# A change to a kernel

A Trainium2 kernel in Tile. Each change is traced through the code before it is run; then its result is given, and at the end why.

## The inputs

From the reference program:

~~~python
kernel_name = 'mk_flamingo_gated_d2_seqx_r4_b9f3e1'
~~~

The reference program's inputs, by name, type and shape:

~~~text
x: float32 [32, 112, 256]
ctx_512: float32 [32, 375, 128]
g_xattn: float32 [2]
g_ffn: float32 [2]
L0_xattn_Wq: float32 [256, 256]
L0_xattn_bq: float32 [256]
L0_xattn_Wk: float32 [128, 256]
L0_xattn_bk: float32 [256]
L0_xattn_Wv: float32 [128, 256]
L0_xattn_bv: float32 [256]
L0_xattn_Wo: float32 [256, 256]
L0_xattn_bo: float32 [256]
L0_ffn_wf: float32 [256, 256]
L0_ffn_uf: float32 [256, 256]
L0_ffn_bf: float32 [256]
L0_ffn_wi: float32 [256, 256]
L0_ffn_ui: float32 [256, 256]
L0_ffn_bi: float32 [256]
L0_ffn_wc: float32 [256, 256]
L0_ffn_uc: float32 [256, 256]
L0_ffn_bc: float32 [256]
L0_ffn_wo: float32 [256, 256]
L0_ffn_uo: float32 [256, 256]
L0_ffn_bo: float32 [256]
L0_ffn_in_c: float32 [256]
L1_xattn_Wq: float32 [256, 1024]
L1_xattn_Wk: float32 [128, 1024]
L1_xattn_Wv: float32 [128, 1024]
L1_xattn_Wo: float32 [1024, 256]
L1_xattn_bo: float32 [256]
L1_ffn_centroids: float32 [64, 256]
L1_ffn_expert_biases: float32 [64]
L1_ffn_Ws_up: float32 [256, 128]
L1_ffn_Ws_down: float32 [128, 256]
L1_ffn_W_up: float32 [64, 256, 128]
L1_ffn_W_down: float32 [64, 128, 256]
~~~

## The kernel

This version passes the check below. Parts that the changes do not touch are left out, as marked.

~~~python
from collections import deque
from contextlib import ExitStack
import concourse.bass as bass
import concourse.tile as tile
from concourse import mybir
from concourse._compat import with_exitstack
from concourse.masks import make_identity
F32 = mybir.dt.float32
F32R = mybir.dt.float32r
BF = mybir.dt.bfloat16
I32 = mybir.dt.int32
AF = mybir.ActivationFunctionType
ALU = mybir.AluOpType
AX = mybir.AxisListType
ET = mybir.EngineType
PSUM = bass.MemoryType.PSUM
DRAM = bass.MemoryType.DRAM
B, S, D = 32, 112, 256
LKV, LKP, DC = 375, 376, 128
NH = 16
KC, NKC = 125, 3
G = 4
NG = B // G
GT = G * S
INNER = 1024
E, F, TOPK = 64, 128, 8
EPS = 1e-5
MAGIC = 0x5F3759DF
REPLACED = -3.0e38
XR, C_W, C_POS, C_TOK = 273, 256, 264, 272
RS = B * S + 128
NT = (B * S * TOPK - E) // 128 + E
NONE = float(1 << 20)
WHY = "built on the chip from counts of at most 3584 rows"
C_BQ, C_BK, C_BV, C_INC, C_BG = 0, 2, 4, 6, 8
R_BO0, R_BOF, R_BO1, R_EB, R_G = 0, 256, 512, 768, 832
NROW = 836
@with_exitstack
def flamingo_kernel(ctx: ExitStack, tc: tile.TileContext, a: dict, out: bass.AP):
    nc = tc.nc
    const = ctx.enter_context(tc.tile_pool(name="const", bufs=1))
    small = ctx.enter_context(tc.tile_pool(name="small", bufs=4))
    dram = ctx.enter_context(tc.tile_pool(name="dram", bufs=1, space=DRAM))
    ident = const.tile([128, 128], F32, tag="ident", name="ident")
    make_identity(nc, ident)
    cols = const.tile([128, 14], F32, tag="cols", name="cols")
    nc.sync.dma_start(cols, a["cols"])
    rows = const.tile([S, NROW], F32, tag="rows", name="rows")
    nc.sync.dma_start(rows, a["rows"].partition_broadcast(S))
    tg = const.tile([S, 4], F32, tag="tg", name="tg")
    nc.scalar.activation(tg, rows[:, R_G : R_G + 4], AF.Tanh)
    xd = dram.tile([B, S, D], F32, tag="xd", name="xd")
    x2d = dram.tile([B, S, D], F32, tag="x2d", name="x2d")
    def inverse_std(var, n, tag):
        v = small.tile([S, n], F32, tag="rs_v", name=f"rs_v_{tag}")
        y = small.tile([S, n], F32, tag="rs_y", name=f"rs_y_{tag}")
        t = small.tile([S, n], F32, tag="rs_t", name=f"rs_t_{tag}")
        nc.vector.tensor_scalar(v, var, EPS, None, ALU.add)
        nc.vector.tensor_scalar(t.bitcast(I32), v.bitcast(I32), 1, None, ALU.logical_shift_right)
        nc.vector.tensor_scalar(y.bitcast(I32), t.bitcast(I32), -1, MAGIC, ALU.mult, ALU.add)
        for _ in range(3):
            nc.vector.tensor_tensor(t, y, y, ALU.mult)
            nc.vector.scalar_tensor_tensor(t, t, -0.5, v, ALU.mult, ALU.mult)
            nc.vector.scalar_tensor_tensor(y, t, 1.5, y, ALU.add, ALU.mult)
        return y
    def row_stats(x4, tag):
        mv = small.tile([S, G, 2], F32, tag="mv", name=f"mv_{tag}")
        for j in range(G):
            st = small.tile([S, 6], F32, tag="bn", name=f"bn_{tag}_{j}")
            nc.vector.bn_stats(st, x4[:, j, :])
            nc.vector.bn_aggr(mv[:, j, :], st)
            yield
        rstd = inverse_std(mv[:, :, 1], G, tag)
        yield
        return mv, rstd
    def split(hi, lo, src, scale=None):
        if scale is None:
            nc.scalar.copy(hi, src)
            nc.vector.tensor_tensor(lo, src, hi.bitcast(F32), ALU.subtract)
        else:
            nc.scalar.activation(hi, src, AF.Copy, scale=scale)
            nc.vector.scalar_tensor_tensor(lo, src, scale, hi.bitcast(F32), ALU.mult, ALU.subtract)
    def iota(t, pattern, up=0):
        nc.gpsimd.iota(t, pattern=pattern, base=0, channel_multiplier=up,
                       allow_small_or_imprecise_dtypes=True)
    cent = const.tile([128, 2, E], F32, tag="cent", name="cent")
    nc.sync.dma_start(cent, a["centT"].rearrange("(c p) e -> p c e", p=128))
    line = const.tile([128, 128], F32, tag="line", name="line")
    iota(line, [[1, 128]])
    part = const.tile([128, 1], F32, tag="part", name="part")
    iota(part, [[0, 1]], 1)
    before = const.tile([S, S], BF, tag="before", name="before")
    nc.vector.tensor_scalar(before, line[:S, :S], part[:S], None, ALU.is_gt)
    ones = const.tile([128, 128], F32, tag="ones", name="ones")
    nc.vector.memset(ones, 1.0)
    onesb = const.tile([S, S], BF, tag="onesb", name="onesb")
    nc.vector.memset(onesb, 1.0)
    tok0 = const.tile([S, G], F32, tag="tok0", name="tok0")
    iota(tok0, [[S * TOPK, G]], TOPK)
    first_row = const.tile([1, E], F32, tag="first_row", name="first_row")
    iota(first_row, [[RS, E]])
    xbuf = dram.tile([E * RS + 128, XR], F32, tag="xbuf", name="xbuf")
    ybuf = dram.tile([B * S * TOPK, D], F32, tag="ybuf", name="ybuf")
    xTd = dram.tile([NG, 128, 2, GT], F32, tag="xTd", name="xTd")
    pad = const.tile([128, XR], F32, tag="pad", name="pad")
# ... lines 106 to 109 left out
    def scatter(group, *args, **kw):
        ins = nc.gpsimd.indirect_dma_start(*args, **kw).ins
        tc.declare_no_dep(ins, group=group, reason="each row is written once")
        tc.add_to_no_dep_group(group, ins)
    def route(g, x4, pool, psum):
        mv, rstd = yield from row_stats(x4, f"e{g}")
        row = pool.tile([S, G, XR], F32, tag="row", name=f"row_{g}", bufs=2)
# ... lines 117 to 122 left out
        xT = pool.tile([128, 2, GT], F32, tag="xTe", name=f"xTe_{g}")
# ... lines 124 to 139 left out
        biased = pool.tile([S, G, E], F32, tag="biased", name=f"biased_{g}")
        rest = pool.tile([S, G, E], F32, tag="rest", name=f"rest_{g}")
        aff = pool.tile([S, G, E], F32, tag="aff", name=f"aff_{g}")
        mask = pool.tile([S, G, E], BF, tag="mask", name=f"mask_{g}")
# ... lines 144 to 148 left out
        for j in range(G):
            top = small.tile([S, TOPK], F32, tag="top", name=f"top_{g}_{j}")
# ... lines 151 to 161 left out
        nc.tensor.matmul(pr, before, mask, start=False, stop=False, **kw)
# ... lines 163 to 168 left out
        slot = pool.tile([S, G, E], F32, tag="rest", name=f"slot_{g}")
# ... lines 170 to 175 left out
        routing["next"] = small.tile([1, E], F32, tag="next", name=f"next_{g}")
        nc.vector.tensor_copy(routing["next"], pc)
# ... lines 178 to 180 left out
        w = pool.tile([S, G, TOPK], F32, tag="w", name=f"w_{g}")
        for j in range(G):
            for k in range(TOPK):
                junk = small.tile([S, E], F32, tag="junk", name=f"junk_{g}_{j}_{k}", bufs=2)
# ... lines 185 to 193 left out
        tot = small.tile([S, G], F32, tag="wtot", name=f"wtot_{g}")
# ... lines 195 to 201 left out
        pos = pool.tile([S, G, TOPK], I32, tag="pos", name=f"pos_{g}", bufs=2)
# ... lines 203 to 214 left out
    xTd0 = dram.tile([B, 128, 2, S], F32, tag="xTd0", name="xTd0")
    kd = [dram.tile([2, D, LKP], F32, tag=f"kd{i}", name=f"kd{i}") for i in range(2)]
    qd = [dram.tile([2, D, GT], F32, tag=f"qd{i}", name=f"qd{i}") for i in range(2)]
    def layer0(cfin):
        with ExitStack() as ph:
            wp = ph.enter_context(tc.tile_pool(name="w0", bufs=1))
            pool = ph.enter_context(tc.tile_pool(name="a0", bufs=2))
            ps_s = ph.enter_context(tc.tile_pool(name="ps_s0", bufs=3, space=PSUM))
            ps_t = ph.enter_context(tc.tile_pool(name="ps_t0", bufs=2, space=PSUM))
            ps_m = ph.enter_context(tc.tile_pool(name="ps_m0", bufs=2, space=PSUM))
            ps_g = ph.enter_context(tc.tile_pool(name="ps_g", bufs=1, space=PSUM))
            def psum(shape, name):
                return ps_m.tile(shape, F32, tag="m", name=name)
            x4s = {}
            def load_x(g):
                x4s[g] = pool.tile([S, G, D], F32, tag="x4", name=f"x4_{g}", bufs=3)
                nc.sync.dma_start(x4s[g], a["x"][g * G : (g + 1) * G].rearrange("b s d -> s b d"))
            raws = {}
            def load_context(b):
                raws[b] = pool.tile([DC, LKP], F32, tag="raw", name=f"raw0_{b}")
                nc.sync.dma_start(raws[b], a["ctxT"][:, b, :])
            load_x(0)
            load_context(0)
            def weights(name, n, width, split_up):
                raw = wp.tile([128, n, width], F32, tag=name, name=f"{name}_raw")
                nc.sync.dma_start(raw, a[name].rearrange("(c p) m -> p c m", p=128))
                if not split_up:
                    return raw
                parts = [wp.tile([128, n, width], F32R, tag=f"{name}{i}", name=f"{name}_{i}") for i in range(2)]
                split(parts[0], parts[1], raw)
                return parts
# ... lines 246 to 249 left out
            sel = wp.tile([8, 2, 128], F32, tag="sel", name="sel")
# ... lines 251 to 254 left out
            hcols = wp.tile([128, 14], F32, tag="hcols", name="hcols")
            nc.vector.tensor_scalar(hcols, cols, 0.5, None, ALU.mult)
            qcols = wp.tile([128, 2], F32, tag="qcols", name="qcols")
            nc.vector.tensor_scalar(qcols, cols[:, C_BQ : C_BQ + 2], 0.25, None, ALU.mult)
            gbo = wp.tile([S, D], F32, tag="gbo0", name="gbo0")
            pb = psum([S, D], "pb")
            for c in range(2):
                bv = wp.tile([128, S], F32, tag=f"bv{c}", name=f"bv{c}")
# ... lines 263 to 265 left out
                nc.tensor.matmul(pb, bv, wo[:, c, :], start=(c == 0), stop=(c == 1))
            nc.vector.tensor_tensor(gbo, pb, rows[:, R_BO0 : R_BO0 + D], ALU.add)
            nc.vector.tensor_scalar(gbo, gbo, tg[:, 0:1], None, ALU.mult)
            fill = deque()
            def step(n=1):
                for _ in range(n):
                    while fill:
                        try:
                            next(fill[0])
                            break
                        except StopIteration:
                            fill.popleft()
            stacks, vs, qstacks = {}, {}, {}
            def stack(t, hi, lo, parts):
                for r in range(2):
                    for s, part in enumerate(parts):
                        src = (hi, lo)[part].rearrange("(j r d) n -> r d j n", r=2, d=16)[r]
                        p0 = 64 * r + 16 * s
                        (nc.sync, nc.scalar)[0].dma_start(t[p0 : p0 + 16].bitcast(F32), src)
            def keys_values(b):
                raw = raws.pop(b)
                cT = [pool.tile([DC, LKP], F32R, tag=f"cT{i}", name=f"c0T{i}_{b}") for i in range(2)]
                nc.gpsimd.tensor_copy(cT[0], raw)
                nc.gpsimd.tensor_tensor(cT[1], raw, cT[0].bitcast(F32), ALU.subtract)
                yield
                k = pool.tile([128, 2, LKP], F32, tag="k", name=f"k_{b}", bufs=1)
                kk = [pool.tile([128, 2, LKP], F32R, tag=f"k{i}", name=f"k{i}_{b}", bufs=1) for i in range(2)]
                for c in range(2):
                    pk = psum([128, LKP], f"pk_{b}_{c}")
                    for i, (u, v) in enumerate(((0, 0), (0, 1), (1, 0))):
                        nc.tensor.matmul(
                            pk, wk[u][:, 0, c * 128 : (c + 1) * 128], cT[v],
                            start=(i == 0), stop=(i == 2),
                        )
                    nc.scalar.activation(
                        k[:, c, :], pk, AF.Identity, bias=cols[:, C_BK + c : C_BK + c + 1]
                    )
                    yield
                nc.gpsimd.tensor_copy(kk[0], k)
                nc.gpsimd.tensor_tensor(kk[1], k, kk[0].bitcast(F32), ALU.subtract)
                for i in range(2):
                    nc.sync.dma_start(
                        kd[i][b % 2].rearrange("(c p) n -> p c n", p=128), kk[i].bitcast(F32)
                    )
                t = pool.tile([128, 8, LKP], F32R, tag="kstack", name=f"kstack_{b}")
                stack(t, kd[0][b % 2], kd[1][b % 2], (0, 1, 0))
                stacks[b] = t
                yield
                v_ = pool.tile([KC, NKC, D], F32, tag="v", name=f"v_{b}")
                for kc in range(NKC):
                    pv = psum([KC, D], f"pv_{b}_{kc}")
                    for i, (u, v) in enumerate(((0, 0), (0, 1), (1, 0))):
                        nc.tensor.matmul(
                            pv, cT[u][:, kc * KC : (kc + 1) * KC], wv[v][:, 0, :],
                            start=(i == 0), stop=(i == 2),
                        )
                    nc.scalar.copy(v_[:, kc, :], pv)
                    yield
                vs[b] = v_
            def queries(g):
                x4 = x4s[g]
                mv, rstd = yield from row_stats(x4, f"q{g}")
                xn = pool.tile([S, G, D], F32, tag="xn", name=f"xn0_{g}", bufs=1)
                for j in range(G):
                    nc.gpsimd.tensor_scalar(
                        xn[:, j, :], x4[:, j, :], mv[:, j, 0:1], rstd[:, j : j + 1],
                        ALU.subtract, ALU.mult,
                    )
                    yield
                nc.gpsimd.tensor_tensor(x4, x4, gbo.unsqueeze(1).to_broadcast([S, G, D]), ALU.add)
                xT = [pool.tile([128, 2, GT], F32R, tag=f"xT{i}", name=f"x0T{i}_{g}", bufs=1) for i in range(2)]
                for c in range(2):
                    pt = psum([128, GT], f"ptq_{g}_{c}")
                    for j in range(G):
                        nc.tensor.transpose(
                            pt[:, j * S : (j + 1) * S], xn[:, j, c * 128 : (c + 1) * 128],
                            ident[:S, :S],
                        )
                    split(xT[0][:, c, :], xT[1][:, c, :], pt)
                    yield
                q = pool.tile([128, 2, GT], F32, tag="k", name=f"q_{g}", bufs=1)
                qq = [pool.tile([128, 2, GT], F32R, tag=f"k{i}", name=f"q{i}_{g}", bufs=1) for i in range(2)]
                for c in range(2):
                    pq = psum([128, GT], f"pq0_{g}_{c}")
                    n = 0
                    for u, v in ((0, 0), (0, 1), (1, 0)):
                        for kc in range(2):
                            nc.tensor.matmul(
                                pq, wq[u][:, kc, c * 128 : (c + 1) * 128], xT[v][:, kc, :],
                                start=(n == 0), stop=(n == 5),
                            )
                            n += 1
                    nc.scalar.activation(
                        q[:, c, :], pq, AF.Identity, bias=qcols[:, c : c + 1], scale=0.25
                    )
                    yield
                nc.gpsimd.tensor_copy(qq[0], q)
                nc.gpsimd.tensor_tensor(qq[1], q, qq[0].bitcast(F32), ALU.subtract)
                for i in range(2):
                    nc.sync.dma_start(
                        qd[i][g % 2].rearrange("(c p) n -> p c n", p=128), qq[i].bitcast(F32)
                    )
                t = pool.tile([128, 8, GT], F32R, tag="qstack", name=f"qstack_{g}")
                stack(t, qd[0][g % 2], qd[1][g % 2], (0, 0, 1))
                qstacks[g] = t
                yield
            state = wp.tile([128, 2, S], F32, tag="c0", name="c0")
# ... lines 373 to 378 left out
            def recur(t0):
                mv = small.tile([S, 2, 2], F32, tag="mvr", name=f"mvr_{t0}")
                for j in range(2):
                    st = small.tile([S, 6], F32, tag="bn", name=f"bnr_{t0}_{j}")
                    nc.vector.bn_stats(st, x4s[t0 // G][:, (t0 + j) % G, :])
                    nc.vector.bn_aggr(mv[:, j, :], st)
                    yield
                rstd = inverse_std(mv[:, :, 1], 2, f"r{t0}")
                yield
                xn = pool.tile([S, 2, D], F32, tag="xnr", name=f"xnr_{t0}")
                xT = pool.tile([128, 2, 2, S], F32, tag="xTr", name=f"xTr_{t0}")
                pt = psum([128, 2, 2, S], f"ptr_{t0}")
                for j in range(2):
                    nc.gpsimd.tensor_scalar(
# ... lines 393 to 403 left out
                for j in range(2):
                    t = t0 + j
                    c = rec["c"]
                    new = pool.tile([128, 2, S], F32, tag="c", name=f"c_{t}")
                    for m in range(2):
                        pg = ps_g.tile([128, 3, S], F32, tag="g", name=f"pg_{t}_{m}")
# ... lines 410 to 425 left out
                        gates = pool.tile([128, 3, S], F32, tag="gates", name=f"gates_{t}_{m}")
# ... lines 427 to 444 left out
            class Item:
                def __init__(self, n):
                    self.n, self.b, self.half = n, n // 2, n % 2
                    self.e = pool.tile([S, 8, LKP], F32, tag="e", name=f"e_{n}")
                    self.nmax = small.tile([S, 8], F32, tag="nmax", name=f"nmax0_{n}")
                    self.tot = small.tile([S, 8], F32, tag="tot", name=f"tot0_{n}")
                    self.pT = pool.tile([KC, NKC, 2, GT], F32, tag="pT", name=f"p0T_{n}")
                def scores(self, j):
                    h = 8 * self.half + j
                    r = slice(64 * (h % 2), 64 * (h % 2) + 48)
                    ps = ps_s.tile([S, LKP], F32, tag="s", name=f"ps0_{self.n}_{j}")
                    t = slice(self.b % G * S, (self.b % G + 1) * S)
                    nc.tensor.matmul(
                        ps, qstacks[self.b // G][r, h // 2, t], stacks[self.b][r, h // 2, :],
                        start=True, stop=True,
                    )
                    nc.vector.tensor_reduce(
                        self.nmax[:, j : j + 1], ps[:, :LKV], AX.X, ALU.max, negate=True
                    )
                    nc.scalar.activation(
                        self.e[:, j, :LKV], ps[:, :LKV], AF.Exp,
                        bias=self.nmax[:, j : j + 1], accum_out=self.tot[:, j : j + 1],
                    )
                def transpose(self, hq, kc):
                    pt = ps_t.tile([KC, GT], F32, tag="t", name=f"pt0_{self.n}_{hq}_{kc}")
                    for j in range(4):
                        nc.tensor.transpose(
                            pt[:, j * S : (j + 1) * S],
                            self.e[:, 4 * hq + j, kc * KC : (kc + 1) * KC], ident[:S, :S],
                        )
                    if (hq * NKC + kc) % 2:
                        nc.scalar.copy(self.pT[:, kc, hq, :], pt)
                    else:
                        nc.vector.tensor_copy(self.pT[:, kc, hq, :], pt)
                def inverse(self):
                    inv = small.tile([S, 8], F32, tag="inv", name=f"inv0_{self.n}")
                    nc.vector.reciprocal(inv, self.tot)
                    pi = psum([8, S], f"pi_{self.n}")
                    nc.tensor.transpose(pi, inv, ident[:S, :S])
                    iT = small.tile([8, S], F32, tag="iT", name=f"iT_{self.n}")
                    nc.vector.tensor_copy(iT, pi)
                    pb = psum([128, 2, S], f"pb_{self.n}")
                    for x in range(2):
                        nc.tensor.matmul(pb[:, x, :], sel[:, x, :], iT, start=True, stop=True)
                    self.invB = pool.tile([128, 2, S], F32, tag="invB", name=f"invB_{self.n}")
                    nc.scalar.copy(self.invB, pb)
                def attend(self):
                    v = vs[self.b]
                    pu = psum([128, 2, S], f"pu0_{self.n}")
                    for kc in range(NKC):
                        for i in range(4):
                            f = 128 * self.half + 32 * i
                            nc.tensor.matmul(
                                pu[32 * i : 32 * i + 32], v[:, kc, f : f + 32],
                                self.pT[:, kc, i // 2, (i % 2) * 2 * S : (i % 2 + 1) * 2 * S],
                                start=(kc == 0), stop=(kc == NKC - 1),
                            )
                    if self.half == 0:
                        os_[self.b] = pool.tile([128, 2, S], F32, tag="o", name=f"o_{self.b}")
                    nc.vector.tensor_tensor(self.invB, pu, self.invB, ALU.mult)
                    nc.vector.tensor_tensor(
                        os_[self.b][:, self.half, :], self.invB[:, 0, :], self.invB[:, 1, :], ALU.add
                    )
                def output(self):
                    if self.half == 0:
                        return
                    b, o = self.b, os_.pop(self.b)
                    po = psum([S, D], f"po0_{b}")
                    for c in range(2):
                        nc.tensor.matmul(po, o[:, c, :], wo[:, c, :], start=(c == 0), stop=(c == 1))
                    xb = x4s[b // G][:, b % G, :]
                    nc.vector.scalar_tensor_tensor(xb, po, tg[:, 0:1], xb, ALU.mult, ALU.add)
                    nc.sync.dma_start(xd[b], xb)
                    if b % 2:
                        fill.append(recur(b - 1))
            for _ in queries(0):
                pass
            load_context(1)
            for _ in keys_values(0):
                pass
            N = 2 * B
# ... lines 526 to 528 left out
            for n in range(N):
                it, prev = items[n], items.pop(n - 1, None)
                b = it.b
                if n % 2 == 0:
                    if b + 2 < B:
                        load_context(b + 2)
                    if b + 1 < B:
                        fill.appendleft(keys_values(b + 1))
                    if b % G == 0 and b + G < B:
                        load_x(b // G + 1)
                    if b % G == 1 and b + G < B:
                        fill.append(queries(b // G + 1))
                nx = None
                if n + 1 < N:
                    if n % 2:
                        while b + 1 not in vs or (b + 1) // G not in qstacks:
                            step()
                    nx = items[n + 1] = Item(n + 1)
                k = 0
                for hq in range(2):
                    for kc in range(NKC):
                        it.transpose(hq, kc)
                        if nx:
                            for _ in range(2 if k < 4 else 1):
                                nx.scores(k)
                                k += 1
                        if hq == 0 and kc == 0 and prev:
                            prev.output()
                        if hq == 0 and kc == 1:
                            it.inverse()
                        step(1)
                it.attend()
                step(1)
            items[N - 1].output()
            while fill:
                step()
            nc.vector.tensor_copy(cfin, rec["c"])
    def recurrence_output(g, pool, psum, w, x4):
        wot, cterm = w
        xT = pool.tile([128, G, 2, S], F32, tag="xn", name=f"xTo_{g}", bufs=1)
        nc.sync.dma_start(xT, xTd0[g * G : (g + 1) * G].rearrange("b p c s -> p b c s"))
        for j in range(G):
            po = psum([S, D], f"ph_{g}_{j}")
            for k in range(2):
                nc.tensor.matmul(po, xT[:, j, k, :], wot[:, k, :], start=(k == 0), stop=(k == 1))
            h = pool.tile([S, D], F32, tag="h0", name=f"h0_{g}_{j}", bufs=1)
            nc.vector.tensor_tensor(h, po, cterm, ALU.add)
            nc.scalar.activation(h, h, AF.Tanh)
            nc.vector.scalar_tensor_tensor(
                x4[:, j, :], h, tg[:, 2:3], x4[:, j, :], ALU.mult, ALU.add
            )
            yield
    qkd = [dram.tile([4, 128, 2, G, DC], F32, tag=f"qkd{i}", name=f"qkd{i}") for i in range(2)]
    def fold_weights(pool, wvo):
        with ExitStack() as ph:
            wp = ph.enter_context(tc.tile_pool(name="w1", bufs=1))
            ps = ph.enter_context(tc.tile_pool(name="ps_f", bufs=3, space=PSUM))
            wt = {}
            for name, n in (("wq1T", D), ("wk1T", DC), ("wv1T", DC), ("wo1", D)):
                wt[name] = wp.tile([128, 8, n], F32, tag=name, name=name)
                nc.sync.dma_start(wt[name], a[name].rearrange("(c p) m -> p c m", p=128))
            for hg in range(4):
                qk = [wp.tile([128, 2, G, DC], F32R, tag=f"qk{i}", name=f"qk{i}_{hg}", bufs=2) for i in range(2)]
                for odd in range(2):
                    pa = ps.tile([128, 2, 2, DC], F32, tag="f", name=f"pqk_{hg}_{odd}")
# ... lines 594 to 604 left out
            for h4 in range(4):
                for odd in range(2):
                    pa = ps.tile([128, 2, D], F32, tag="f", name=f"pvo_{h4}_{odd}")
# ... lines 608 to 615 left out
    def attention1(cfin):
        with ExitStack() as ph:
            wp = ph.enter_context(tc.tile_pool(name="wvo", bufs=1))
            wvo = [wp.tile([128, NH, D], F32R, tag=f"wvo{i}", name=f"wvo{i}") for i in range(2)]
            gbo = wp.tile([S, D], F32, tag="gbo", name="gbo")
            nc.vector.tensor_scalar(gbo, rows[:, R_BO1 : R_BO1 + D], tg[:, 1:2], None, ALU.mult)
            wot = wp.tile([128, 2, D], F32, tag="wot", name="wot")
            nc.sync.dma_start(wot, a["wot"].rearrange("(c p) m -> p c m", p=128))
            fold_weights(wp, wvo)
            pool = ph.enter_context(tc.tile_pool(name="a1", bufs=2))
            rpool = ph.enter_context(tc.tile_pool(name="route", bufs=1))
            ps_s = ph.enter_context(tc.tile_pool(name="ps_s", bufs=3, space=PSUM))
            ps_t = ph.enter_context(tc.tile_pool(name="ps_t", bufs=2, space=PSUM))
            ps_m = ph.enter_context(tc.tile_pool(name="ps_m", bufs=1, space=PSUM))
            ps_o = ph.enter_context(tc.tile_pool(name="ps_o", bufs=1, space=PSUM))
            def psum_t(shape, name):
                return ps_t.tile(shape, F32, tag="t", name=name)
            fill = deque()
            def step(n=1):
                for _ in range(n):
                    while fill:
                        try:
                            next(fill[0])
                            break
                        except StopIteration:
                            fill.popleft()
            xgs, xTs, cts, qks, qs = {}, {}, {}, {}, {}
            def context(b):
                raw = pool.tile([DC, LKP], F32, tag="rawT", name=f"rawT_{b}")
                nc.sync.dma_start(raw, a["ctxT"][:, b, :])
                rawn = pool.tile([KC, NKC, DC], F32, tag="rawN", name=f"rawN_{b}")
                nc.sync.dma_start(rawn, a["ctx"][b].rearrange("(c p) d -> p c d", p=KC))
                cT = [pool.tile([DC, LKP], F32R, tag=f"cT{i}", name=f"cT{i}_{b}", bufs=6) for i in range(2)]
                cN = [pool.tile([KC, NKC, DC], F32R, tag=f"cN{i}", name=f"cN{i}_{b}", bufs=6) for i in range(2)]
                for t, r in ((cT, raw), (cN, rawn)):
                    nc.gpsimd.tensor_copy(t[0], r)
                    nc.gpsimd.tensor_tensor(t[1], r, t[0].bitcast(F32), ALU.subtract)
                cts[b] = (cT, cN)
            def load_x(g):
                xgs[g] = pool.tile([S, G, D], F32, tag="xg", name=f"xg_{g}")
                nc.sync.dma_start(xgs[g], xd[g * G : (g + 1) * G].rearrange("b s d -> s b d"))
            def prepare(g):
# ... lines 658 to 660 left out
                xn = pool.tile([S, G, D], F32, tag="xn", name=f"xn_{g}", bufs=1)
# ... lines 662 to 670 left out
                xT = [pool.tile([128, 2, GT], F32R, tag=f"xT{i}", name=f"xT{i}_{g}") for i in range(2)]
# ... lines 672 to 681 left out
            def load_qk(k):
                qks[k] = [pool.tile([128, 2, G, DC], F32R, tag=f"qk{i}", name=f"qk{i}_{k}") for i in range(2)]
                for i in range(2):
                    nc.sync.dma_start(qks[k][i].bitcast(F32), qkd[i][k % 4])
            def queries(k, j):
                w, xT = qks[k], xTs[k // 4]
                pq = ps_m.tile([128, GT], F32, tag="m", name=f"pq_{k}_{j}")
                n = 0
                for u, v in ((0, 0), (0, 1), (1, 0)):
                    for c in range(2):
                        nc.tensor.matmul(
                            pq, w[u][:, c, j, :], xT[v][:, c, :], start=(n == 0), stop=(n == 5)
                        )
                        n += 1
                q = [pool.tile([128, GT], F32R, tag=f"q{i}", name=f"q{i}_{k}_{j}", bufs=7) for i in range(2)]
                split(q[0], q[1], pq)
                qs[k, j] = q
            po = {}
            class Item:
                def __init__(self, n):
                    self.n, self.k, self.b4 = n, n // 4, n % 4
                    self.g, self.hg = n // 16, n // 4 % 4
                    self.b = self.g * G + self.b4
                    self.p = pool.tile([S, G, LKP], F32, tag="p", name=f"p_{n}")
                    self.nmax = small.tile([S, 4], F32, tag="nmax", name=f"nmax_{n}")
                    self.tot = small.tile([S, 4], F32, tag="tot", name=f"tot_{n}")
                    self.inv = small.tile([S, 4], F32, tag="inv", name=f"inv_{n}")
                    self.pT = {}
                def scores(self, j):
                    cT, q = cts[self.b][0], qs[self.k, j]
                    ps = ps_s.tile([S, LKP], F32, tag="s", name=f"ps_{self.n}_{j}")
                    t = slice(self.b4 * S, (self.b4 + 1) * S)
                    for i, (u, v) in enumerate(((0, 0), (0, 1), (1, 0))):
                        nc.tensor.matmul(ps, q[u][:, t], cT[v], start=(i == 0), stop=(i == 2))
                    nc.vector.tensor_reduce(
                        self.nmax[:, j : j + 1], ps[:, :LKV], AX.X, ALU.max, negate=True
                    )
                    nc.scalar.activation(
                        self.p[:, j, :LKV], ps[:, :LKV], AF.Exp,
                        bias=self.nmax[:, j : j + 1], accum_out=self.tot[:, j : j + 1],
                    )
                def normalise(self, j0):
                    js = slice(j0, j0 + 2)
                    nc.vector.reciprocal(self.inv[:, js], self.tot[:, js])
                    nc.vector.tensor_scalar(
                        self.p[:, j0, :LKV], self.p[:, j0, :LKV], self.inv[:, j0 : j0 + 1],
                        None, ALU.mult,
                    )
                    j1 = j0 + 1
                    nc.scalar.activation(
                        self.p[:, j1, :LKV], self.p[:, j1, :LKV], AF.Copy,
                        scale=self.inv[:, j1 : j1 + 1],
                    )
                def transpose(self, kc):
                    pt = psum_t([KC, GT], f"pt_{self.n}_{kc}")
                    for j in range(4):
                        nc.tensor.transpose(
                            pt[:, j * S : (j + 1) * S], self.p[:, j, kc * KC : (kc + 1) * KC],
                            ident[:S, :S],
                        )
                    pT = [pool.tile([KC, GT], F32R, tag=f"pT{i}", name=f"pT{i}_{self.n}_{kc}", bufs=4) for i in range(2)]
                    split(pT[0], pT[1], pt)
                    self.pT[kc] = pT
                def attend(self, kc):
                    if kc == 0:
                        self.pu = ps_m.tile([128, GT], F32, tag="m", name=f"pu_{self.n}")
                    cN, pT = cts[self.b][1], self.pT[kc]
                    for i, (u, v) in enumerate(((0, 0), (1, 0), (0, 1))):
                        nc.tensor.matmul(
                            self.pu, cN[u][:, kc, :], pT[v],
                            start=(kc == 0 and i == 0), stop=(kc == 2 and i == 2),
                        )
                    if kc == 2:
                        self.u = [pool.tile([128, GT], F32R, tag=f"u{i}", name=f"u{i}_{self.n}") for i in range(2)]
                        split(self.u[0], self.u[1], self.pu)
                def output(self):
                    if self.hg == 0 and self.b4 % 2 == 0:
                        po[self.b4 // 2] = ps_o.tile(
                            [S, 2, D], F32, tag=f"o{self.b4 // 2}", name=f"po_{self.n}"
                        )
                    o = po[self.b4 // 2][:, self.b4 % 2, :]
                    for i, (u, v) in enumerate(((0, 0), (0, 1), (1, 0))):
                        for j in range(4):
                            nc.tensor.matmul(
                                o, self.u[u][:, j * S : (j + 1) * S], wvo[v][:, 4 * self.hg + j, :],
                                start=(self.hg == 0 and self.b4 % 2 == 0 and i == 0 and j == 0),
                                stop=(self.hg == 3 and self.b4 % 2 == 1 and i == 2 and j == 3),
                                skip_group_check=True,
                            )
                    if self.hg == 3:
                        xb = xgs[self.g][:, self.b4, :]
                        nc.vector.scalar_tensor_tensor(xb, o, tg[:, 1:2], xb, ALU.mult, ALU.add)
                        if self.b4 == 3:
                            nc.sync.dma_start(
                                x2d[self.g * G : (self.g + 1) * G].rearrange("b s d -> s b d"),
                                xgs[self.g],
                            )
                            fill.append(route(self.g, xgs[self.g], rpool, psum_t))
# ... lines 780 to 783 left out
            cterm = wp.tile([S, D], F32, tag="cterm", name="cterm")
            uot = pool.tile([128, 2, D], F32, tag="xn", name="uot", bufs=1)
# ... lines 786 to 800 left out
            N = 16 * NG
# ... lines 802 to 841 left out
    def experts():
        with ExitStack() as ph:
            wp = ph.enter_context(tc.tile_pool(name="we", bufs=1))
            w = wp.tile([128, E, 512], F32, tag="w", name="w")
# ... lines 846 to 848 left out
            xs = wp.tile([S, B, D], F32, tag="xs", name="xs")
            nc.sync.dma_start(xs, x2d.rearrange("b s d -> s b d"))
            su = wp.tile([128, 2, F], F32, tag="su", name="su")
            nc.sync.dma_start(su, a["ws_up"].rearrange("(c p) f -> p c f", p=128))
            sdn = wp.tile([F, D], F32, tag="sdn", name="sdn")
            nc.sync.dma_start(sdn, a["ws_down"])
            slot1 = wp.tile([128, NT], F32, tag="slot1", name="slot1")
            rowi = wp.tile([1, NT], I32, tag="rowi", name="rowi")
            wcol = wp.tile([1, NT], I32, tag="wcol", name="wcol")
            k8 = wp.tile([128, TOPK], F32, tag="k8", name="k8")
            iota(k8, [[1, TOPK]])
            with ExitStack() as p2:
                tp = p2.enter_context(tc.tile_pool(name="tiles", bufs=1))
                pl = p2.enter_context(tc.tile_pool(name="pl", bufs=1, space=PSUM))
                nxt = routing["next"]
                nxi = tp.tile([1, E], I32, tag="nxi", name="nxi")
# ... lines 865 to 871 left out
                cnt = tp.tile([1, E], F32, tag="cnt", name="cnt")
                nc.vector.tensor_tensor(cnt, nxt, first_row, ALU.subtract)
                pcc = pl.tile([E, 1], F32, tag="pcc", name="pcc")
                nc.tensor.matmul(pcc, cnt, ones[:1, :1], start=True, stop=True)
                full = tp.tile([E, B * S // 128], F32, tag="full", name="full")
                iota(full, [[128, B * S // 128]])
                cc = tp.tile([E, 1], F32, tag="cc", name="cc")
                nc.vector.tensor_copy(cc, pcc)
                nt = tp.tile([E, 1], F32, tag="nt", name="nt")
                nc.vector.tensor_scalar(full, full, cc, 0.0, ALU.is_lt, ALU.add, accum_out=nt)
                upto = tp.tile([E, E], F32, tag="upto", name="upto")
                nc.vector.tensor_scalar(upto, line[:E, :E], part[:E], None, ALU.is_ge)
                pe = pl.tile([E, 1], F32, tag="pe", name="pe")
                nc.tensor.matmul(pe, upto, nt, start=True, stop=True)
                end = tp.tile([E, 1], F32, tag="end", name="end")
                nc.vector.tensor_copy(end, pe)
                ti = tp.tile([128, NT], F32, tag="ti", name="ti")
                iota(ti, [[1, NT]])
                past = tp.tile([E, NT], F32, tag="past", name="past")
                nc.vector.tensor_scalar(past, ti[:E], end, None, ALU.is_ge)
                ntb = tp.tile([E, 128], F32, tag="ntb", name="ntb")
                nc.vector.tensor_scalar(ntb, ones[:E], nt, None, ALU.mult)
                pex = pl.tile([128, NT], F32, tag="pex", name="pex")
                nc.tensor.matmul(pex, ones[:E], past, start=True, stop=True)
                pst = pl.tile([128, NT], F32, tag="pst", name="pst")
# ... lines 897 to 905 left out
            ps_t = ph.enter_context(tc.tile_pool(name="ps_te", bufs=2, space=PSUM))
            ps_u = ph.enter_context(tc.tile_pool(name="ps_u", bufs=2, space=PSUM))
            ps_y = ph.enter_context(tc.tile_pool(name="ps_y", bufs=2, space=PSUM))
            def shared(g, pool):
                xT = pool.tile([128, 2, GT], F32, tag="xTs", name=f"xTs_{g}")
                nc.sync.dma_start(xT, xTd[g])
                pu = ps_u.tile([F, GT], F32, tag="u", name=f"pus_{g}")
                for k in range(2):
                    nc.tensor.matmul(pu, su[:, k, :], xT[:, k, :], start=(k == 0), stop=(k == 1))
                h = pool.tile([F, GT], F32, tag="hs", name=f"hs_{g}")
                nc.scalar.activation(h, pu, AF.Silu)
                for j in range(G):
                    py = ps_y.tile([S, D], F32, tag="y", name=f"pys_{g}_{j}")
# ... lines 919 to 921 left out
            with tc.tile_pool(name="sh", bufs=2) as pool:
                for g in range(NG):
                    shared(g, pool)
            def load(i, pool):
                r = nc.values_load(
                    rowi[:1, i : i + 1], engines=(ET.SP,), min_val=0, max_val=E * RS,
                    skip_runtime_bounds_check_because=WHY,
                )
                xr = pool.tile([128, XR], F32, tag="xr", name=f"xr_{i}", bufs=5)
                nc.sync.dma_start(xr, xbuf[bass.ds(r, 128), :])
                return xr
            def column(i, engine):
                return nc.values_load(
                    wcol[:1, i : i + 1], engines=(engine,), min_val=0, max_val=(E - 1) * 512,
                    skip_runtime_bounds_check_because=WHY,
                )
            def up(i, xr, pool):
                wu = pool.tile([128, 2, F], F32, tag="wu", name=f"wu_{i}")
# ... lines 940 to 943 left out
                pt = ps_t.tile([128, 2, 128], F32, tag="t", name=f"pte_{i}")
                for c in range(2):
                    nc.tensor.transpose(pt[:, c, :], xr[:, c * 128 : (c + 1) * 128], ident)
                xT = pool.tile([128, 2, 128], F32, tag="xT", name=f"xT_{i}")
                nc.vector.tensor_copy(xT, pt)
                pu = ps_u.tile([F, 128], F32, tag="u", name=f"pu_{i}")
                for c in range(2):
                    nc.tensor.matmul(pu, wu[:, c, :], xT[:, c, :], start=(c == 0), stop=(c == 1))
                h = pool.tile([F, 128], F32, tag="h", name=f"h_{i}")
                nc.scalar.activation(h, pu, AF.Silu)
                wd = pool.tile([128, 2], F32, tag="wd", name=f"wd_{i}")
                junk = pool.tile([128, 2, TOPK], F32, tag="junk", name=f"junk_{i}")
# ... lines 956 to 960 left out
                to = pool.tile([128, 1], I32, tag="to", name=f"to_{i}", bufs=6)
                nc.vector.tensor_scalar(to, wd[:, 1:2], xr[:, C_TOK : C_TOK + 1], None, ALU.add)
                return h, wd, to
            def down(i, h, wd, to, pool):
                py = ps_y.tile([128, D], F32, tag="y", name=f"py_{i}")
                nc.tensor.matmul(
                    py, h, wflat[:, bass.ds(column(i, ET.PE) + 2 * F, D)], start=True, stop=True
                )
                y = pool.tile([128, D], F32, tag="y", name=f"y_{i}", bufs=6)
                nc.scalar.activation(y, py, AF.Copy, scale=wd[:, 0:1])
                scatter(
                    "y", ybuf, bass.IndirectOffsetOnAxis(ap=to, axis=0), y, None,
                    bounds_check=B * S * TOPK - 1, oob_is_err=False,
                )
            with tc.tile_pool(name="e", bufs=3) as pool:
# ... lines 976 to 985 left out
            with tc.tile_pool(name="ec", bufs=2) as pool:
                for b in range(B):
                    yb = pool.tile([S, TOPK, D], F32, tag="yb", name=f"yb_{b}")
# ... lines 989 to 992 left out
                    yr = pool.tile([S, D], F32, tag="yr", name=f"yr_{b}")
# ... lines 994 to 1002 left out
    cfin = const.tile([128, 2, S], F32, tag="cfin", name="cfin")
# ... lines 1004 to 1007 left out
def kernel(**inputs):
# ... lines 1009 to 1012 left out
    def col(*names):
        return [i[n].reshape(2, 128).T for n in names]
# ... lines 1015 to 1017 left out
    ctxT = np.zeros((DC, B, LKP), np.float32)
# ... lines 1019 to 1051 left out
    aps = {
        k[3:]: nc.dram_tensor(k, v.shape, mybir.dt.from_np(v.dtype), kind="ExternalInput").ap()
        for k, v in arrays.items()
    }
    out = nc.dram_tensor("out", (B, S, D), F32, kind="ExternalOutput").ap()
# ... lines 1057 to 1060 left out
~~~

## The check

Each version is built for the chip and then run in the instruction-level simulator with its race detector on. The run must end, and the outputs must be finite and agree with the reference within bounds. A version can fail by a data race, a semaphore race, a deadlock, NaN or inf, wrong values, a read of memory that it has not written, or a refusal by the build. The simulator fills memory that was never written with NaN and refuses most reads of bytes that still belong to an earlier tile. Tile gives a tile its slot at its first write; tiles of one tag take their slots in the order in which the code first writes them, while other ready work may be reordered; a deadlock over slots is found when the kernel is built.

## Change 1, to the kernel above

~~~diff
--- before.py
+++ after.py
@@ -80,6 +80,33 @@
         else:
             nc.scalar.activation(hi, src, AF.Copy, scale=scale)
             nc.vector.scalar_tensor_tensor(lo, src, scale, hi.bitcast(F32), ALU.mult, ALU.subtract)
+    class Fill:
+        def __init__(self, *names):
+            self.queues = {n: deque() for n in names}
+            self.order = deque(names)
+        def add(self, name, pieces):
+            self.queues[name].append(pieces)
+        def one(self, name):
+            q = self.queues[name]
+            while q:
+                try:
+                    next(q[0])
+                    return True
+                except StopIteration:
+                    q.popleft()
+            return False
+        def step(self, n=1, name=None):
+            for _ in range(n):
+                if name:
+                    self.one(name)
+                    continue
+                for _ in range(len(self.order)):
+                    self.order.rotate(-1)
+                    if self.one(self.order[-1]):
+                        break
+        def drain(self, name=None):
+            while any([self.one(m) for m in ([name] if name else self.order)]):
+                pass
     def iota(t, pattern, up=0):
         nc.gpsimd.iota(t, pattern=pattern, base=0, channel_multiplier=up,
                        allow_small_or_imprecise_dtypes=True)
@@ -219,7 +246,8 @@
         with ExitStack() as ph:
             wp = ph.enter_context(tc.tile_pool(name="w0", bufs=1))
             pool = ph.enter_context(tc.tile_pool(name="a0", bufs=2))
-            ps_s = ph.enter_context(tc.tile_pool(name="ps_s0", bufs=3, space=PSUM))
+            ps_s = ph.enter_context(tc.tile_pool(name="ps_s0", bufs=2, space=PSUM))
+            ps_u = ph.enter_context(tc.tile_pool(name="ps_u0", bufs=1, space=PSUM))
             ps_t = ph.enter_context(tc.tile_pool(name="ps_t0", bufs=2, space=PSUM))
             ps_m = ph.enter_context(tc.tile_pool(name="ps_m0", bufs=2, space=PSUM))
             ps_g = ph.enter_context(tc.tile_pool(name="ps_g", bufs=1, space=PSUM))
@@ -229,10 +257,14 @@
             def load_x(g):
                 x4s[g] = pool.tile([S, G, D], F32, tag="x4", name=f"x4_{g}", bufs=3)
                 nc.sync.dma_start(x4s[g], a["x"][g * G : (g + 1) * G].rearrange("b s d -> s b d"))
-            raws = {}
+            cTs = {}
             def load_context(b):
-                raws[b] = pool.tile([DC, LKP], F32, tag="raw", name=f"raw0_{b}")
-                nc.sync.dma_start(raws[b], a["ctxT"][:, b, :])
+                raw = pool.tile([DC, LKP], F32, tag="raw", name=f"raw0_{b}", bufs=1)
+                nc.sync.dma_start(raw, a["ctxT"][:, b, :])
+                cT = [pool.tile([DC, LKP], F32R, tag=f"cT{i}", name=f"c0T{i}_{b}") for i in range(2)]
+                nc.gpsimd.tensor_copy(cT[0], raw)
+                nc.gpsimd.tensor_tensor(cT[1], raw, cT[0].bitcast(F32), ALU.subtract)
+                cTs[b] = cT
             load_x(0)
             load_context(0)
             def weights(name, n, width, split_up):
@@ -266,15 +298,8 @@
                 nc.tensor.matmul(pb, bv, wo[:, c, :], start=(c == 0), stop=(c == 1))
             nc.vector.tensor_tensor(gbo, pb, rows[:, R_BO0 : R_BO0 + D], ALU.add)
             nc.vector.tensor_scalar(gbo, gbo, tg[:, 0:1], None, ALU.mult)
-            fill = deque()
-            def step(n=1):
-                for _ in range(n):
-                    while fill:
-                        try:
-                            next(fill[0])
-                            break
-                        except StopIteration:
-                            fill.popleft()
+            fill = Fill("keys", "recurrence", "queries")
+            step = fill.step
             stacks, vs, qstacks = {}, {}, {}
             def stack(t, hi, lo, parts):
                 for r in range(2):
@@ -283,11 +308,7 @@
                         p0 = 64 * r + 16 * s
                         (nc.sync, nc.scalar)[0].dma_start(t[p0 : p0 + 16].bitcast(F32), src)
             def keys_values(b):
-                raw = raws.pop(b)
-                cT = [pool.tile([DC, LKP], F32R, tag=f"cT{i}", name=f"c0T{i}_{b}") for i in range(2)]
-                nc.gpsimd.tensor_copy(cT[0], raw)
-                nc.gpsimd.tensor_tensor(cT[1], raw, cT[0].bitcast(F32), ALU.subtract)
-                yield
+                cT = cTs.pop(b)
                 k = pool.tile([128, 2, LKP], F32, tag="k", name=f"k_{b}", bufs=1)
                 kk = [pool.tile([128, 2, LKP], F32R, tag=f"k{i}", name=f"k{i}_{b}", bufs=1) for i in range(2)]
                 for c in range(2):
@@ -300,7 +321,6 @@
                     nc.scalar.activation(
                         k[:, c, :], pk, AF.Identity, bias=cols[:, C_BK + c : C_BK + c + 1]
                     )
-                    yield
                 nc.gpsimd.tensor_copy(kk[0], k)
                 nc.gpsimd.tensor_tensor(kk[1], k, kk[0].bitcast(F32), ALU.subtract)
                 for i in range(2):
@@ -343,8 +363,8 @@
                         )
                     split(xT[0][:, c, :], xT[1][:, c, :], pt)
                     yield
-                q = pool.tile([128, 2, GT], F32, tag="k", name=f"q_{g}", bufs=1)
-                qq = [pool.tile([128, 2, GT], F32R, tag=f"k{i}", name=f"q{i}_{g}", bufs=1) for i in range(2)]
+                q = pool.tile([128, 2, GT], F32, tag="q", name=f"q_{g}", bufs=1)
+                qq = [pool.tile([128, 2, GT], F32R, tag=f"q{i}", name=f"q{i}_{g}", bufs=1) for i in range(2)]
                 for c in range(2):
                     pq = psum([128, GT], f"pq0_{g}_{c}")
                     n = 0
@@ -385,7 +405,7 @@
                     yield
                 rstd = inverse_std(mv[:, :, 1], 2, f"r{t0}")
                 yield
-                xn = pool.tile([S, 2, D], F32, tag="xnr", name=f"xnr_{t0}")
+                xn = pool.tile([S, 2, D], F32, tag="xnr", name=f"xnr_{t0}", bufs=1)
                 xT = pool.tile([128, 2, 2, S], F32, tag="xTr", name=f"xTr_{t0}")
                 pt = psum([128, 2, 2, S], f"ptr_{t0}")
                 for j in range(2):
@@ -488,20 +508,22 @@
                         nc.tensor.matmul(pb[:, x, :], sel[:, x, :], iT, start=True, stop=True)
                     self.invB = pool.tile([128, 2, S], F32, tag="invB", name=f"invB_{self.n}")
                     nc.scalar.copy(self.invB, pb)
-                def attend(self):
+                def attend(self, kc):
                     v = vs[self.b]
-                    pu = psum([128, 2, S], f"pu0_{self.n}")
-                    for kc in range(NKC):
-                        for i in range(4):
-                            f = 128 * self.half + 32 * i
-                            nc.tensor.matmul(
-                                pu[32 * i : 32 * i + 32], v[:, kc, f : f + 32],
-                                self.pT[:, kc, i // 2, (i % 2) * 2 * S : (i % 2 + 1) * 2 * S],
-                                start=(kc == 0), stop=(kc == NKC - 1),
-                            )
+                    if kc == 0:
+                        self.pu = ps_u.tile([128, 2, S], F32, tag="u", name=f"pu0_{self.n}")
+                    for i in range(4):
+                        f = 128 * self.half + 32 * i
+                        nc.tensor.matmul(
+                            self.pu[32 * i : 32 * i + 32], v[:, kc, f : f + 32],
+                            self.pT[:, kc, i // 2, (i % 2) * 2 * S : (i % 2 + 1) * 2 * S],
+                            start=(kc == 0), stop=(kc == NKC - 1),
+                        )
+                    if kc < NKC - 1:
+                        return
                     if self.half == 0:
                         os_[self.b] = pool.tile([128, 2, S], F32, tag="o", name=f"o_{self.b}")
-                    nc.vector.tensor_tensor(self.invB, pu, self.invB, ALU.mult)
+                    nc.vector.tensor_tensor(self.invB, self.pu, self.invB, ALU.mult)
                     nc.vector.tensor_tensor(
                         os_[self.b][:, self.half, :], self.invB[:, 0, :], self.invB[:, 1, :], ALU.add
                     )
@@ -516,7 +538,7 @@
                     nc.vector.scalar_tensor_tensor(xb, po, tg[:, 0:1], xb, ALU.mult, ALU.add)
                     nc.sync.dma_start(xd[b], xb)
                     if b % 2:
-                        fill.append(recur(b - 1))
+                        fill.add("recurrence", recur(b - 1))
             for _ in queries(0):
                 pass
             load_context(1)
@@ -530,38 +552,42 @@
                 it, prev = items[n], items.pop(n - 1, None)
                 b = it.b
                 if n % 2 == 0:
+                    if b + 1 < B:
+                        fill.add("keys", keys_values(b + 1))
+                        step(1, "keys")
                     if b + 2 < B:
                         load_context(b + 2)
-                    if b + 1 < B:
-                        fill.appendleft(keys_values(b + 1))
                     if b % G == 0 and b + G < B:
                         load_x(b // G + 1)
                     if b % G == 1 and b + G < B:
-                        fill.append(queries(b // G + 1))
+                        fill.add("queries", queries(b // G + 1))
                 nx = None
                 if n + 1 < N:
                     if n % 2:
-                        while b + 1 not in vs or (b + 1) // G not in qstacks:
-                            step()
+                        fill.drain("keys")
+                        if b % G == G - 1:
+                            fill.drain("queries")
                     nx = items[n + 1] = Item(n + 1)
                 k = 0
-                for hq in range(2):
-                    for kc in range(NKC):
-                        it.transpose(hq, kc)
-                        if nx:
-                            for _ in range(2 if k < 4 else 1):
-                                nx.scores(k)
-                                k += 1
-                        if hq == 0 and kc == 0 and prev:
+                for s in range(6):
+                    kc, hq = s // 2, s % 2
+                    it.transpose(hq, kc)
+                    if nx:
+                        for _ in range((2, 1, 1)[s % 3]):
+                            nx.scores(k)
+                            k += 1
+                    if s == 0 and prev:
+                        prev.attend(2)
+                    if s == 1:
+                        it.inverse()
+                        if prev:
                             prev.output()
-                        if hq == 0 and kc == 1:
-                            it.inverse()
-                        step(1)
-                it.attend()
-                step(1)
+                    if s in (2, 4):
+                        it.attend(s // 2 - 1)
+                    step(2 if s % 3 == 2 else 1)
+            items[N - 1].attend(2)
             items[N - 1].output()
-            while fill:
-                step()
+            fill.drain()
             nc.vector.tensor_copy(cfin, rec["c"])
     def recurrence_output(g, pool, psum, w, x4):
         wot, cterm = w
~~~

### Trace

1. The diff, in order.
 - `class Fill`: host Python; three named queues and a rotating `order`.
 - PSUM pools: `ps_s0` goes 3 to 2, new `ps_u0` has 1.
 - `load_context`: `raw` goes 2 to 1 buffer; `cT0/cT1` are now written here and handed on in `cTs`.
 - The `fill` deque becomes `Fill("keys", "recurrence", "queries")`.
 - `keys_values`: pops `cTs`, loses two kinds of yield (after `cT`, after each `k` half).
 - `queries`: tags `k,k0,k1` become `q,q0,q1`, one buffer each.
 - `recur`: `xnr` goes to 1 buffer.
 - `attend(kc)`: one third per call, `self.pu` in `ps_u0`, tag `u`.
 - `output`: adds to the recurrence queue.
 - Main loop: new order of keys, loads, drains, transposes, attends, output and steps; tail rewritten.

2. PSUM banks. `ps_s0` 2, `ps_u0` 1, `ps_t0` 2, `ps_m0` 2, `ps_g` 1: total 8. The widest tile is `[*, GT]` or `[128, 2, 2, S]`, 448 fp32 = 1792 B, one bank. `pu` is 224 fp32. The Trainium skill's PSUM page gives 8 banks of 2 KiB, so this fits exactly.

3. SBUF growth in `a0`. Added: `q`, `q0`, `q1` at 2*448*4 = 3584 B, 10752 B in all. Removed: the three `k` tags shrink from 3584 to 2*376*4 = 3008 (1728 B), `raw` one buffer of 1504 B, `xnr` one of 2048 B. Net +5472 B.

4. Does the total still fit? `a0` by printed tags: x4 12288, raw 1504, cT 6016, k 9024, q 10752, kstack 24064, v 6144, xn 4096, xT 7168, qstack 28672, xnr 2048, xTr 3584, c 1792, gates 2688, e 24064, pT 21504, invB 1792, o 1792: 168992 B.
 `const` is about 8288, `small` about 4736. `w0` with the split q, k, v weights and `wo` (assuming widths of 256) is about 14336 plus 3936. That makes roughly 200.3 kB against about 212,800 B usable. The recurrence weights and its hidden temporaries are in left-out lines, with about 12.5 kB remaining. The sum cannot be closed from the printed lines; this stays an open risk.

5. `Fill`. `one` resumes the head; on `StopIteration` it pops and tries the next. `step` without a name rotates at most three times until one queue yields. `drain("keys")` repeats until `one` returns False, which leaves the queue empty. `any([...])` builds the whole list, so every queue is tried, and `one` does not alter `order`. `step(1, "keys")` matches `step(self, n=1, name=None)`. No Python fault.

6. `cTs` by hand. Before the loop: contexts 0 and 1 are loaded, `keys_values(0)` pops 0. n=0: keys(1) is queued and `step(1, "keys")` pops `cTs[1]`; then `load_context(2)`. n=2b: `cTs[b+1]` was stored at n=2b-2. n=60 (b=30): keys(31) pops 31; no further load. n=62: nothing added.
 Slots: `cT_{b+2}` takes the slot of `cT_b`, whose readers ended when `fill.drain("keys")` ran at n=2b-1 (for b=0, in the prologue). `raw` with one slot waits only for the two gpsimd reads just before it in the code. Closed.

7. `k` tags with one buffer. `k`, `kk` are written and stored before the first remaining yield, after `stack`. Only one keys generator lives at a time. Would round robin cross `q` with `k`? `queries` does yield between the two `pq` halves, but it now has its own tags, so no cross wait arises.

8. `kstack` and `v`, two slots. `kstack_{b+1}` is written at n=2b; it displaces `kstack_{b-1}`, last read by the scores of item 2b-1, issued at n=2b-2. `v_{b+1}` displaces `v_{b-1}`, last read by item 2b-1's `attend(2)` at n=2b, s=0. Is `v_{b+1}` written before that? The early `step(1, "keys")` stops at the yield after `stacks[b] = t`; the next piece can run only at the `step` ending s=0, after `prev.attend(2)`. Closed by that yield.

9. The six slots of trip n. `kc, hq = s // 2, s % 2` gives (0,0),(0,1),(1,0),(1,1),(2,0),(2,1). Scores are 2,1,1,2,1,1 = 8, so k covers 0..7. `attend(0)` at s=2 follows both kc=0 transposes; `attend(1)` at s=4 follows both kc=1; `attend(2)` at trip n+1, s=0 follows both kc=2. All six `pT` blocks are written before they are read.

10. Lifetimes over the late `attend(2)`. `pT_{n+1}` is first written at trip n+1 s=0 and displaces `pT_{n-1}`, last read at trip n s=0. `e_{n+1}` at trip n displaces `e_{n-1}`, whose transposes ended at trip n-1. `invB_n` is written at s=1, and the two slots hold n-1 and n. `pu_n` is first written at s=2, after `pu_{n-1}` was read by the vector multiply at s=0. One bank suffices.

11. Accumulation in `pu`. Each i writes `32*i : 32*i+32`, its own quadrant, with `start=(kc == 0)`. The Trainium skill's PSUM page says a first matmul clears bits per bank and quadrant, so the four groups do not clear one another. Between kc calls other matmuls write other tiles, hence other banks. The sums survive the split.

12. `o` and output. Item 2b creates `os_[b]` in its `attend(2)` at trip 2b+1; item 2b+1 fills half 1 at trip 2b+2 s=0; `prev.output()` comes at s=1. Last: item 62 at trip 63 s=0, item 63 by `items[N - 1].attend(2)` and then `output()`. `items.pop(n - 1, None)` leaves item 63 in place.

13. Readiness. At odd n the keys are drained, so `stacks[b+1]` exists. Queries(g+1) are queued at b%4==1 and drained at b%4==3 before `Item(n+1)`. The gbo addition to `x4` inside `queries` therefore precedes that group's first output.

14. Can the recurrence fall behind, now that nothing forces it? `load_x(g+2)` at n=8(g+1) needs the slot of `x4_{g-1}`, read by a recur queued at n=8g s=1. A long lag would place its `bn` tiles after later ones and could deadlock. Steps per four b: 8 trips * 8 = 64. Queries take 14, keys 4*4 less 4 explicit = 12, leaving at least 38 for two recurs, 19 pieces each. Three yields are printed; the rest are left out. With four (j, m) blocks, even three yields each gives about 17. This is likely enough, though not closed by a printed line.

15. Held tiles across yields. `rs_y` has four slots and at most two open holders (one queries, one recur). A `ptr` tile held over a yield would take one of the two `m` slots; the other users finish within their piece, and `pu` no longer uses `m`. `xnr` with one slot serves recurs that run one after another.

16. Weighing. The order of every printed tile is sound. The riskiest new access is item n-1's `attend(2)` reading `v`, `pT` and `invB` one trip late; the yield after `stacks[b] = t` and `prev.attend(2)` at s=0 close it. The remaining risks are the SBUF total of step 4, a build refusal met before anything else, and the lag of step 14. Neither is shown by the printed lines. The forecast is a pass.

Verdict before the run: it passes the check (chance of passing: 77 in 100).

### Result

The version passed the check.

## Why change 1 passed

A near version deadlocked:

~~~text
DeadlockException: Deadlock detected!
Tile x4_3_2857 (needed by I-2858, InstDMACopy from kernel.py::259) is waiting for a slot of tag 'x4' of pool 'a0' (bufs=3); all of that tag's slots are held by x4_0_128, x4_1_372, x4_2_1551.
Tile k_3_898 (needed by I-905, InstActivation from kernel.py::321) is waiting for a slot of tag 'k' of pool 'a0' (bufs=1); all of that tag's slots are held by q_1_879.
Tile pv_3_0_953 (needed by I-954, InstMatmult from kernel.py::338) is waiting for a slot of tag 'm' of pool 'ps_m0' (bufs=2); all of that tag's slots are held by pk_3_0_901, pk_3_1_906.
[cut]
~~~

From that version to this one:

~~~diff
--- before.py
+++ after.py
@@ -364,6 +364,6 @@
                     split(xT[0][:, c, :], xT[1][:, c, :], pt)
                     yield
-                q = pool.tile([128, 2, GT], F32, tag="k", name=f"q_{g}", bufs=1)
-                qq = [pool.tile([128, 2, GT], F32R, tag=f"k{i}", name=f"q{i}_{g}", bufs=1) for i in range(2)]
+                q = pool.tile([128, 2, GT], F32, tag="q", name=f"q_{g}", bufs=1)
+                qq = [pool.tile([128, 2, GT], F32R, tag=f"q{i}", name=f"q{i}_{g}", bufs=1) for i in range(2)]
                 for c in range(2):
                     pq = psum([128, GT], f"pq0_{g}_{c}")
@@ -406,5 +406,5 @@
                 rstd = inverse_std(mv[:, :, 1], 2, f"r{t0}")
                 yield
-                xn = pool.tile([S, 2, D], F32, tag="xnr", name=f"xnr_{t0}")
+                xn = pool.tile([S, 2, D], F32, tag="xnr", name=f"xnr_{t0}", bufs=1)
                 xT = pool.tile([128, 2, 2, S], F32, tag="xTr", name=f"xTr_{t0}")
                 pt = psum([128, 2, 2, S], f"ptr_{t0}")
~~~

The easiest break was a tile held across a yield while another queue needs its slot. `queries` writes `q` in two halves with a `yield` between them, and `Fill.step` now rotates between the queues. The line that keeps this right is `tag="q"` in place of `tag="k"`, with `tag=f"q{i}"` for the rounded pair.

In the near version `q_1_879` took the only slot of tag `k`. The next keys piece then wrote `pk_3_0_901` and needed `k_3_898`. The message shows that tile waiting for `q_1_879`. Both `m` banks were held by `pk_3_0_901` and `pk_3_1_906`. The rounding of `q` into tags `k0` and `k1` stands later in the code, behind that keys piece's first writes of those tags, so the slot could not come free. `x4_3_2857` is likely a consequence further down.

The deciding rule, first writes of one tag in code order, comes from the check's description; the held slots come from the message. The shared tag also stands in the passing kernel. There `fill.appendleft(keys_values(b + 1))` and `next(fill[0])` ran keys to their end before `queries` resumed. That no keys generator was put in front between the two halves there is likely a matter of step counts. The `xnr` line gives back 2048 bytes, likely to pay for the 10752 new ones; that was not run separately.

On a chip. No chip run of this version is shown, and a pass in the simulator leaves that open.

The trace in hindsight. Step 7 decided it: it named the separate tags, and the near version's message confirms the hazard of the shared tag. Steps 2, 8, 10 and 11 close the bank count and the late `attend(2)`, and recount correctly. Step 4 recounts to 200288 of about 212,800 bytes, leaving about 12,500, but rested on left-out allocations; the pass settles that the space suffices. Step 14 recounts to 64 - 14 - 12 = 38 steps, or 19 for each recurrence. Its "about 17" was a guess at left-out yields: the three printed pieces plus twelve assumed make 15. The pass settles that the lag causes no deadlock here. Step 15's `ptr` doubt also rested on left-out lines, and the build found no deadlock over it.

To carry over. When generators that ran head first are changed to take turns, check every single-buffer tag shared between two of them for a tile held over a yield, together with the PSUM slots its remaining half needs.
